# A change to a kernel

A Trainium2 kernel in Tile for eight cores. Each change is traced through the code before it is run; then its result is given, and at the end why.

## The inputs

From the reference program:

~~~python
kernel_name = 'mk_prb_d1_jaxref_r4_faa65b'
~~~

The reference program's inputs, by name, type and shape, before any split over the cores:

~~~text
L0_attn_x: bfloat16 [16, 512, 256]
L0_attn_Wq: bfloat16 [512, 256]
L0_attn_Wkv_down: bfloat16 [64, 256]
L0_attn_Wk_up: bfloat16 [512, 64]
L0_attn_Wv_up: bfloat16 [512, 64]
L0_attn_Wo: bfloat16 [256, 512]
L0_ffn_w_gate: bfloat16 [704, 256]
L0_ffn_w_up: bfloat16 [704, 256]
L0_ffn_w_down: bfloat16 [256, 704]
~~~

## The kernel

This version passes the check below.

~~~python
import concourse.bass as bass
from concourse import mybir
from concourse.kernels.custom_comms.mesh import tile_mesh_allgather_device
from concourse.libnrt import PhysicalAddress, get_dma_mask_from_physical, logical_to_physical_core_id
F32 = mybir.dt.float32
F16 = mybir.dt.float16
BF = mybir.dt.bfloat16
I32 = mybir.dt.int32
U16 = mybir.dt.uint16
A = mybir.AluOpType
AF = mybir.ActivationFunctionType
X = mybir.AxisListType.X
ALL = ("core_a", "core_b", "hbm")
GROUPS = [list(range(8))]
NT = 8
NH = 16
LEAD = 3
MAGIC = 1.5 * 2.0**22
NORM_ON_ACT = range(0, NH, 2)
def input_shard_spec():
    return {
        "L0_attn_x": (ALL, None, None),
        "L0_ffn_w_gate": (("core_a", "core_b"), "hbm"),
        "L0_ffn_w_up": (("core_a", "core_b"), "hbm"),
        "L0_ffn_w_down": (ALL, None),
    }
def gather_on_rank0(tc, cc, recv, out, mine):
    for arm in tc.SwitchCoreId([mybir.EngineType.Pool]):
        me = arm.logical % 8
        phys = [logical_to_physical_core_id(arm.logical - me + r, arm.node_id_4, trn_type="TRN2") for r in range(8)]
        masks = [get_dma_mask_from_physical(p, phys[0]) for p in phys]
        to = PhysicalAddress.from_phys(phys[0])
        cc.remote_dma(out[:, me], mine, remote_sem=recv, pid=to.pnc, routing_id=to.rid, dma_engine_mask=masks[me])
        if me == 0:
            cc.wait_inc(recv, sum(m.bit_count() for m in masks), acquire=[out])
def v16(ap):
    return ap.rearrange("p (b j) -> p b j", j=16)
def ajb(ap):
    return ap.rearrange("p (a j b) -> p a j b", a=4, j=16)
def bc(ap):
    return ap.rearrange("p (a b) -> p a b", a=4)[:, :, None, :].to_broadcast([128, 4, 16, 11])
def fp4_grid(nc, pool, P, F, y, y3, out, scale_bc, tag):
    e = pool.tile([P, F], F32, name="e_" + tag, bufs=2 if tag == "x" else 1)
    nc.vector.tensor_scalar(e[:].bitcast(I32), y.bitcast(I32), 0x7F800000, None, A.bitwise_and)
    nc.vector.tensor_scalar(e[:], e[:], 1.0, MAGIC, A.max, A.mult)
    nc.gpsimd.tensor_tensor(y, y, e[:], A.add)
    nc.gpsimd.tensor_tensor(y, y, e[:], A.subtract)
    nc.gpsimd.tensor_tensor(out, y3, scale_bc, A.mult)
def kernel(tc, ins, outs):
    nc = tc.nc
    out = outs[0]
    x = ins["L0_attn_x"]
    with (
        tc.sbuf_pool(name="const", bufs=1) as cp,
        tc.sbuf_pool(name="work", bufs=2) as wp,
        tc.sbuf_pool(name="pexp", bufs=3) as ep,
        tc.psum_pool(name="psA", bufs=2) as pA,
        tc.psum_pool(name="psB", bufs=3) as pB,
        tc.psum_pool(name="psC", bufs=3) as pC,
        tc.manual_schedule(engines={mybir.EngineType.PE}),
    ):
        xb = cp.tile([128, NT, 256], BF, name="xb")
        xf = x[:, :, :].rearrange("b (t p) d -> p (b t) d", p=128)
        nc.sync.dma_start(out=xb[:, 0:2, :], in_=xf[:, 0:2, :])
        nc.scalar.dma_start(out=xb[:, 2:4, :], in_=xf[:, 2:4, :])
        wkv = cp.tile([64, 256], BF, name="wkv")
        nc.scalar.dma_start(out=wkv[:], in_=ins["L0_attn_Wkv_down"][:, :])
        wk = cp.tile([128, 4, 64], BF, name="wk")
        nc.scalar.dma_start(out=wk[:], in_=ins["L0_attn_Wk_up"][:, :].rearrange("(k p) m -> p k m", p=128))
        wq = cp.tile([128, 4, 256], BF, name="wq")
        nc.scalar.dma_start(out=wq[:], in_=ins["L0_attn_Wq"][:, :].rearrange("(k p) m -> p k m", p=128))
        for i in range(2, 4):
            nc.sync.dma_start(out=xb[:, 2 * i : 2 * i + 2, :], in_=xf[:, 2 * i : 2 * i + 2, :])
        wgu = cp.tile([88, 4, 128], BF, name="wgu")
        nc.sync.dma_start(out=wgu[:, 0:2, :], in_=ins["L0_ffn_w_gate"][:, :].rearrange("(h p) c -> p h c", p=88))
        nc.sync.dma_start(out=wgu[:, 2:4, :], in_=ins["L0_ffn_w_up"][:, :].rearrange("(h p) c -> p h c", p=88))
        wd = cp.tile([32, 704], BF, name="wd")
        nc.sync.dma_start(out=wd[:], in_=ins["L0_ffn_w_down"][:, :])
        wv = cp.tile([128, 4, 64], BF, name="wv")
        nc.sync.dma_start(out=wv[:], in_=ins["L0_attn_Wv_up"][:, :].rearrange("(k p) m -> p k m", p=128))
        wo = cp.tile([128, 2, 512], BF, name="wo")
        nc.sync.dma_start(out=wo[:], in_=ins["L0_attn_Wo"][:, :].rearrange("(k p) m -> p k m", p=128))
        warm = cp.tile([128, 512], BF, name="warm")
        nc.vector.memset(warm[:], 0.0)
        mhalf = cp.tile([128, 4], F32, name="mhalf")
        nc.vector.memset(mhalf[:], -0.5)
        idf = cp.tile([128, 128], F32, name="idf")
        nc.gpsimd.memset(idf[:], 0.0)
        nc.gpsimd.affine_select(
            out=idf[:], in_=idf[:], compare_op=A.not_equal, fill=1.0, base=0,
            pattern=[[-1, 128]], channel_multiplier=1,
        )
        idh = cp.tile([128, 128], F16, name="idh")
        nc.vector.tensor_copy(idh[:], idf[:])
        idb = cp.tile([128, 128], BF, name="idb")
        nc.vector.tensor_copy(idb[:], idf[:])
        LT = [cp.tile([128, 1024], F16, name=f"LT{i}") for i in range(2)]
        QA = [cp.tile([128, 8, 512], F16, name=f"QA{i}") for i in range(2)]
        LR = [slice(0, 64), slice(64, 128)]
        ZR = [slice(64, 128), slice(0, 64)]
        OR = [slice(64, 65), slice(0, 1)]
        for i in range(2):
            eng = (nc.vector, nc.gpsimd)[i]
            eng.memset(LT[i][ZR[i], :], 0.0)
            eng.memset(LT[i][OR[i], :], -1.0)
            for g in (0, 4):
                eng.memset(QA[i][ZR[i], g : g + 4, :], 0.0)
        Ln = cp.tile([128, NT, 65], F16, name="Ln")
        nc.gpsimd.memset(Ln[:, :, 64:65], 1.0)
        def warm_up(n):
            for _ in range(n):
                pwm = pB.tile([128, 512], F32, name="pwm", tag="B")
                nc.tensor.matmul(pwm[:], warm[:, 0:128], warm[:], start=True, stop=True)
        st = cp.tile([128, NT, 6], F32, name="st")
        mv = cp.tile([128, NT, 2], F32, name="mv")
        rstd = cp.tile([128, NT], F32, name="rstd")
        nmean = cp.tile([128, NT], F32, name="nmean")
        xn = cp.tile([128, NT, 256], F16, name="xn")
        xn32 = cp.tile([128, NT, 256], F32, name="xn32")
        xnT = cp.tile([128, 2, 1024], F16, name="xnT")
        def layernorm(hb):
            ts = range(4 * hb, 4 * hb + 4)
            sl = slice(4 * hb, 4 * hb + 4)
            sl = slice(4 * hb, 4 * hb + 4)
            for t in ts:
                nc.vector.bn_stats(st[:, t, :], xb[:, t, :])
                nc.vector.bn_aggr(mv[:, t, :], st[:, t, :])
            nc.vector.tensor_scalar(rstd[:, sl], mv[:, sl, 1], 1e-5, None, A.add)
            nc.gpsimd.tensor_tensor(rstd[:, sl], rstd[:, sl], mhalf[:], A.pow)
            nc.vector.scalar_tensor_tensor(nmean[:, sl], mv[:, sl, 0], -1.0, rstd[:, sl], A.mult, A.mult)
            for t in ts:
                nc.vector.tensor_scalar(xn[:, t, :], xb[:, t, :], mv[:, t, 0:1], rstd[:, t : t + 1], A.subtract, A.mult)
        def xn_transpose(hb):
            ts = range(4 * hb, 4 * hb + 4)
            for k in range(2):
                pt = pC.tile([128, 4, 128], F16, name="pt", tag="C")
                for t in ts:
                    nc.tensor.transpose(pt[:, t - 4 * hb, :], xn[:, t, k * 128 : k * 128 + 128], idh[:])
                nc.scalar.copy(xnT[:, k, hb * 512 : hb * 512 + 512], pt[:].rearrange("p a b -> p (a b)"))
        wkvT = cp.tile([128, 2, 128], F16, name="wkvT")
        Mw = cp.tile([128, 2, 4, 128], F16, name="Mw")
        def weights_qk():
            pw = pC.tile([128, 2, 64], BF, name="pw", tag="C")
            for k in range(2):
                nc.tensor.transpose(pw[:, k, :], wkv[:, k * 128 : k * 128 + 128], idb[0:64, 0:64])
            nc.scalar.copy(wkvT[:, :, 0:64], pw[:])
            nc.scalar.copy(wkvT[:, :, 64:128], pw[:])
            for par in range(2):
                pm = pA.tile([128, 2, 4, 64], F32, name="pm", tag="A")
                for mt in range(2):
                    for pr in range(4):
                        nc.tensor.matmul(
                            pm[:, mt, pr, :],
                            wq[64 * par : 64 * par + 64, pr, mt * 128 : mt * 128 + 128],
                            wk[64 * par : 64 * par + 64, pr, :],
                            start=True, stop=True,
                        )
                nc.scalar.mul(Mw[:, :, :, 64 * par : 64 * par + 64], pm[:], 0.125)
        def latents(b):
            tk = slice(b * 512, b * 512 + 512)
            pl = pA.tile([128, 512], F32, name="pl", tag="A")
            for k in range(2):
                nc.tensor.matmul(pl[:], wkvT[:, k, :], xnT[:, k, tk], start=(k == 0), stop=(k == 1))
            nc.vector.tensor_copy(LT[0][0:64, tk], pl[0:64, :])
            nc.scalar.copy(LT[1][64:128, tk], pl[64:128, :])
        def latents_n(b):
            pn = pA.tile([128, 4, 64], F32, name="pn", tag="A")
            for t in range(4):
                for k in range(2):
                    nc.tensor.matmul(
                        pn[:, t, :], xnT[:, k, (4 * b + t) * 128 : (4 * b + t + 1) * 128], wkvT[:, k, 0:64],
                        start=(k == 0), stop=(k == 1),
                    )
            nc.scalar.copy(Ln[:, 4 * b : 4 * b + 4, 0:64], pn[:])
        def queries(g):
            b, pr = divmod(g, 4)
            pq = pC.tile([128, 512], F32, name="pq", tag="C")
            for k in range(2):
                nc.tensor.matmul(
                    pq[:], Mw[:, k, pr, :], xnT[:, k, b * 512 : b * 512 + 512], start=(k == 0), stop=(k == 1)
                )
            nc.scalar.copy(QA[0][0:64, g, :], pq[0:64, :])
            nc.scalar.copy(QA[1][64:128, g, :], pq[64:128, :])
        def quant_w(w3, P, NB, tag):
            F = NB * 16
            am = wp.tile([P, NB], F32, name="am_" + tag)
            nc.vector.tensor_reduce(am[:], w3, X, A.max, apply_absolute_value=True)
            nc.vector.tensor_scalar(am[:], am[:], 1.0 / 6.0, 1e-12, A.mult, A.max)
            iv = wp.tile([P, NB], F32, name="iv_" + tag)
            nc.vector.reciprocal(iv[:], am[:])
            nc.vector.tensor_scalar(iv[:], iv[:], 1.0 - 2.0**-22, None, A.mult)
            y = wp.tile([P, F], F32, name="y_" + tag, bufs=1)
            nc.gpsimd.tensor_tensor(v16(y[:]), w3, iv[:, :, None].to_broadcast([P, NB, 16]), A.mult)
            return y, am
        wguq = cp.tile([88, 4, 128], F16, name="wguq")
        wdq = cp.tile([32, 704], F16, name="wdq")
        wsend = cp.tile([128, 544], F16, name="wsend")
        wall = cp.tile([128, 8, 544], F16, name="wall")
        def quant_weights():
            nc.gpsimd.memset(wsend[64:128, 512:544], 0.0)
            fl = "p a b -> p (a b)"
            y, am = quant_w(v16(wgu[:].rearrange(fl)), 88, 32, "gu")
            fp4_grid(
                nc, wp, 88, 512, y[:], v16(y[:]), v16(wguq[:].rearrange(fl)), am[:, :, None].to_broadcast([88, 32, 16]), "gu"
            )
            y, am = quant_w(v16(wd[:]), 32, 44, "d")
            fp4_grid(
                nc, wp, 32, 704, y[:], y[:].rearrange("p (a b j) -> p a b j", a=4, j=16),
                wdq[:].rearrange("p (a j b) -> p a b j", a=4, j=16),
                am[:].rearrange("p (a b) -> p a b", a=4)[:, :, :, None].to_broadcast([32, 4, 11, 16]), "d",
            )
        def send_weights():
            pg = pC.tile([128, 4, 88], F16, name="pg", tag="C")
            for i in range(4):
                nc.tensor.transpose(pg[:, i, :], wguq[:, i, :], idh[0:88, 0:88])
            nc.vector.tensor_copy(
                wsend[:, 0:352].rearrange("p (m j b) -> p m j b", m=2, j=16),
                pg[:].rearrange("p a b -> p (a b)").rearrange("p (m b j) -> p m j b", m=2, j=16),
            )
            pd = pC.tile([128, 6, 32], F16, name="pd", tag="C")
            for c in range(6):
                n = 128 if c < 5 else 64
                nc.tensor.transpose(pd[0:n, c, :], wdq[:, c * 128 : c * 128 + n], idh[0:32, 0:32])
            ds = wsend[:, 352:544].rearrange("p (c o) -> p c o", c=6)
            nc.vector.tensor_copy(ds[:, 0:5, :], pd[:, 0:5, :])
            nc.vector.tensor_copy(ds[0:64, 5, :], pd[0:64, 5, :])
            tile_mesh_allgather_device(tc, wall[:], wsend[:], "R p f -> S p R f", replica_groups=GROUPS)
        wak = wall[:].rearrange("p (a k) n -> p a k n", k=2)
        def w_up(m, k, hf):
            return wak[:, 2 * hf : 2 * hf + 2, k, 176 * m : 176 * m + 176]
        def w_down(c):
            return wall[:, :, 352 + 32 * c : 384 + 32 * c]
        woT = cp.tile([128, 4, 256], BF, name="woT")
        BT = cp.tile([128, 4, 256], F16, name="BT")
        def weights_vo(step):
            if step == 0:
                pwo = pC.tile([128, 4, 256], BF, name="pwo", tag="C")
                for dt_ in range(4):
                    for ot in range(2):
                        nc.tensor.transpose(
                            pwo[:, dt_, ot * 128 : ot * 128 + 128], wo[:, ot, dt_ * 128 : dt_ * 128 + 128], idb[:]
                        )
                nc.scalar.copy(woT[:], pwo[:])
                return
            half = step - 1
            pb = pC.tile([128, 2, 256], F32, name="pb", tag="C")
            for par in range(2):
                ps = slice(64 * par, 64 * par + 64)
                for i in range(2):
                    pr = 2 * half + i
                    nc.tensor.matmul(pb[ps, i, :], wv[ps, pr, :], woT[ps, pr, :], start=True, stop=True)
            nc.scalar.copy(BT[:, 2 * half : 2 * half + 2, :], pb[:])
        xq = cp.tile([128, NT, 256], F16, name="xq")
        xqT = cp.tile([128, 2, 1024], F16, name="xqT")
        def normal_x(t2):
            for t in (t2, t2 + 1):
                nc.scalar.activation(
                    xn32[:, t, :], xb[:, t, :], AF.Identity, bias=nmean[:, t : t + 1], scale=rstd[:, t : t + 1]
                )
        def quant_x(t2):
            fl = "p t (b j) -> p (t b) j"
            d3 = xn32[:, t2 : t2 + 2, :].rearrange(fl, j=16)
            am = wp.tile([128, 32], F32, name="am_x")
            nc.vector.tensor_reduce(am[:], d3, X, A.max, apply_absolute_value=True)
            nc.vector.tensor_scalar(am[:], am[:], 1.0 / 6.0, 1e-12, A.mult, A.max)
            iv = wp.tile([128, 32], F32, name="iv_x")
            nc.vector.reciprocal(iv[:], am[:])
            y = wp.tile([128, 512], F32, name="y_x")
            nc.gpsimd.tensor_tensor(v16(y[:]), d3, iv[:, :, None].to_broadcast([128, 32, 16]), A.mult)
            fp4_grid(
                nc, wp, 128, 512, y[:], v16(y[:]), xq[:, t2 : t2 + 2, :].rearrange(fl, j=16),
                am[:, :, None].to_broadcast([128, 32, 16]), "x",
            )
        def xq_transpose(t2):
            px = pC.tile([128, 2, 2, 128], F16, name="px", tag="C")
            for i in range(2):
                for k in range(2):
                    nc.tensor.transpose(px[:, k, i, :], xq[:, t2 + i, k * 128 : k * 128 + 128], idh[:])
            nc.scalar.copy(xqT[:, :, t2 * 128 : t2 * 128 + 256], px[:].rearrange("p k t c -> p k (t c)"))
        On = cp.tile([128, NT, 512], F16, name="On")
        OT = cp.tile([128, 4, 1024], F16, name="OT")
        mcs, PTs, pos_ = {}, {}, {}
        def head(h):
            g, par = divmod(h, 2)
            return g, par, g // 4, g % 4
        def s_max(h, qt):
            g, par, b, pr = head(h)
            if par == 0 and qt == 0:
                mcs[g] = wp.tile([128, 2, 4], F16, name="mc", bufs=3)
            ps = pB.tile([128, 512], F32, name="ps", tag="B")
            nc.tensor.matmul(
                ps[:], QA[par][:, g, qt:512:4], LT[par][:, b * 512 : b * 512 + 512],
                start=True, stop=True,
            )
            nc.vector.tensor_reduce(mcs[g][:, par, qt : qt + 1], ps[:], X, A.max)
            if qt == 3:
                nc.sync.dma_start(out=QA[par][OR[par], g, :], in_=mcs[g][:, par, :])
        def scores(h, kt):
            g, par, b, pr = head(h)
            if kt == 0:
                PTs[h] = ep.tile([128, 4, 512], F16, name="PT")
            sT = pA.tile([128, 512], F32, name="sT", tag="A")
            ks = slice((4 * b + kt) * 128, (4 * b + kt) * 128 + 128)
            nc.tensor.matmul(sT[:], LT[par][:, ks], QA[par][:, g, :], start=True, stop=True)
            nc.scalar.activation(PTs[h][:, kt, :], sT[:], AF.Exp)
        def av(h, qt):
            g, par, b, pr = head(h)
            if qt == 0:
                pos_[h] = pC.tile([128, 4, 65], F32, name="po", tag="C")
            for kt in range(4):
                nc.tensor.matmul(
                    pos_[h][:, qt, :], PTs[h][:, kt, qt * 128 : qt * 128 + 128], Ln[:, 4 * b + kt, :],
                    start=(kt == 0), stop=(kt == 3),
                )
            if qt == 3:
                po = pos_[h]
                rl = wp.tile([128, 4], F32, name="rl")
                nc.vector.reciprocal(rl[:], po[:, :, 64])
                hh = 2 * pr + par
                if h in NORM_ON_ACT:
                    for q in range(4):
                        nc.scalar.mul(On[:, 4 * b + q, hh * 64 : hh * 64 + 64], po[:, q, 0:64], rl[:, q : q + 1])
                else:
                    nc.vector.tensor_tensor(
                        On[:, 4 * b : 4 * b + 4, hh * 64 : hh * 64 + 64], po[:, :, 0:64],
                        rl[:, :, None].to_broadcast([128, 4, 64]), A.mult,
                    )
        def o_transpose(g):
            b, pr = divmod(g, 4)
            pot = pC.tile([128, 4, 128], F16, name="pot", tag="C")
            for qt in range(4):
                nc.tensor.transpose(pot[:, qt, :], On[:, 4 * b + qt, pr * 128 : pr * 128 + 128], idh[:])
            nc.scalar.copy(OT[:, pr, b * 512 : b * 512 + 512], pot[:].rearrange("p a b -> p (a b)"))
        def scores2(s, i):
            qh, h = s // 8, 8 + s % 8
            g, par, b, pr = head(h)
            if i == 0:
                PTs[NH + s] = ep.tile([128, 4, 256], F16, name="PT2")
            pool, tag = (pA, "A") if s < 6 or i == 0 else (pB, "B")
            sT = pool.tile([128, 2, 256], F32, name="sT2", tag=tag)
            for k in range(2):
                ks = slice((4 + 2 * i + k) * 128, (4 + 2 * i + k) * 128 + 128)
                nc.tensor.matmul(
                    sT[:, k, :], LT[par][:, ks], QA[par][:, g, 256 * qh : 256 * qh + 256], start=True, stop=True
                )
            nc.scalar.activation(PTs[NH + s][:, 2 * i : 2 * i + 2, :], sT[:], AF.Exp)
        def av2(s, i):
            qh, hh_ = s // 8, s % 8
            if i == 0:
                pos_[NH + s] = pC.tile([128, 2, 65], F32, name="po2", tag="C")
            po = pos_[NH + s]
            for kt in range(4):
                nc.tensor.matmul(
                    po[:, i, :], PTs[NH + s][:, kt, i * 128 : i * 128 + 128], Ln[:, 4 + kt, :],
                    start=(kt == 0), stop=(kt == 3),
                )
            if i == 1:
                rl = wp.tile([128, 2], F32, name="rl2")
                nc.vector.reciprocal(rl[:], po[:, :, 64])
                t0 = 4 + 2 * qh
                if s % 2 == 0:
                    for q in range(2):
                        nc.scalar.mul(On[:, t0 + q, hh_ * 64 : hh_ * 64 + 64], po[:, q, 0:64], rl[:, q : q + 1])
                else:
                    nc.vector.tensor_tensor(
                        On[:, t0 : t0 + 2, hh_ * 64 : hh_ * 64 + 64], po[:, :, 0:64],
                        rl[:, :, None].to_broadcast([128, 2, 64]), A.mult,
                    )
        def o_transpose2(pr, qh):
            t0 = 4 + 2 * qh
            pot = pC.tile([128, 2, 128], F16, name="pot2", tag="C")
            for q in range(2):
                nc.tensor.transpose(pot[:, q, :], On[:, t0 + q, pr * 128 : pr * 128 + 128], idh[:])
            nc.scalar.copy(OT[:, pr, t0 * 128 : t0 * 128 + 256], pot[:].rearrange("p a b -> p (a b)"))
        hh = cp.tile([128, NT, 704], F16, name="hh")
        mine = cp.tile([128, NT, 256], BF, name="mine")
        acc = cp.tile([128, 2, 256], F32, name="acc")
        hqT_s = {}
        hq_s = [cp.tile([128, 768], BF, name=f"hq{i}") for i in range(3)]
        for i in range(3):
            nc.gpsimd.memset(hq_s[i][:, 704:768], 0.0)
        def ffn_up(t, hf):
            pgu = []
            for m, pool, tag in ((0, pA, "A"), (1, pC, "C")):
                p2 = pool.tile([128, 2, 176], F32, name="p2" + tag, tag=tag)
                for k in range(2):
                    nc.tensor.matmul(
                        p2[:], xqT[:, k, t * 128 : t * 128 + 128], w_up(m, k, hf), start=(k == 0), stop=(k == 1)
                    )
                pgu.append(p2)
            sg = wp.tile([128, 2, 176], F32, name="sg", bufs=3)
            nc.scalar.activation(sg[:], pgu[0][:], AF.Silu)
            nc.vector.scalar_tensor_tensor(
                hh[:, t, 352 * hf : 352 * hf + 352].rearrange("p (a n) -> p a n", a=2),
                sg[:], 2.0**-7, pgu[1][:], A.mult, A.mult,
            )
        def ffn_quant(t):
            h = hh[:, t, :]
            hm = wp.tile([128, 44], F32, name="hm", bufs=3)
            nc.vector.tensor_reduce(hm[:], h.rearrange("p (a j b) -> p a b j", a=4, j=16), X, A.max, apply_absolute_value=True)
            nc.vector.tensor_scalar(hm[:], hm[:], 2.0**21 / 6.0, 1e-12 * 2.0**14, A.mult, A.max)
            hi = wp.tile([128, 44], F32, name="hi", bufs=3)
            nc.vector.reciprocal(hi[:], hm[:])
            hi16 = wp.tile([128, 44], F16, name="hi16", bufs=3)
            nc.vector.tensor_scalar(hi16[:], hi[:], 128.0, 60000.0, A.mult, A.min)
            yh = wp.tile([128, 704], F16, name="yh", bufs=3)
            nc.vector.tensor_tensor(ajb(yh[:]), ajb(h), bc(hi16[:]), A.mult)
            yu = yh[:].bitcast(U16)
            nc.vector.tensor_scalar(yu, yu, 255, None, A.add)
            nc.vector.tensor_scalar(yu, yu, 0xFE00, None, A.bitwise_and)
            nc.gpsimd.tensor_tensor(ajb(hq_s[t % 3][:, 0:704]), ajb(yh[:]), bc(hm[:]), A.mult)
        def hq_transpose(t):
            pht = pC.tile([128, 6, 128], BF, name="pht", tag="C")
            for c in range(6):
                nc.tensor.transpose(pht[:, c, :], hq_s[t % 3][:, c * 128 : c * 128 + 128], idb[:])
            hqT = wp.tile([128, 6, 128], BF, name="hqT")
            if t < 4:
                nc.scalar.copy(hqT[:], pht[:])
            else:
                nc.vector.tensor_copy(hqT[:], pht[:])
            hqT_s[t] = hqT
        def ffn_down(t, prs):
            hqT = hqT_s.pop(t)
            pf = pC.tile([128, 256], F32, name="pf", tag="C")
            nc.tensor.matmul(pf[:], idb[:], xb[:, t, :], start=True, stop=False)
            for pr in prs:
                nc.tensor.matmul(pf[:], OT[:, pr, t * 128 : t * 128 + 128], BT[:, pr, :], start=False, stop=False)
            pf3 = pf[:].rearrange("p (r o) -> p r o", r=8)
            for c in range(6):
                nc.tensor.matmul(pf3, hqT[:, c, :], w_down(c), start=False, stop=(c == 5))
            if len(prs) == 4:
                nc.scalar.copy(mine[:, t, :], pf[:])
            else:
                nc.scalar.copy(acc[:, t - 6, :], pf[:])
        def attn_out(t, prs):
            pf = pC.tile([128, 256], F32, name="pf2", tag="C")
            for pr in prs:
                nc.tensor.matmul(
                    pf[:], OT[:, pr, t * 128 : t * 128 + 128], BT[:, pr, :], start=(pr == prs[0]), stop=(pr == prs[-1])
                )
            nc.vector.tensor_tensor(mine[:, t, :], pf[:], acc[:, t - 6, :], A.add)
        of = out[:, :, :].rearrange("(r b) (t p) d -> p r b t d", r=8, p=128)
        CH = ((0, 2), (2, 2), (4, 2), (6, 1), (7, 1))
        evs = {t0: cp.tile([128, 8, n, 256], BF, name=f"every{t0}") for t0, n in CH}
        def clear_out():
            for e in evs.values():
                nc.gpsimd.memset(e[:].bitcast(F32), 0.0)
        def send_out(i):
            t0, n = CH[i]
            gather_on_rank0(tc, cc, cc.sems[i], evs[t0][:], mine[:, t0 : t0 + n, :])
            for t in range(n):
                nc.sync.dma_start(out=of[:, :, t0 // 4, t0 % 4 + t, :], in_=evs[t0][:, :, t, :])
        due, clock = [], [0]
        def later(n, f, *a):
            due.append((clock[0] + n, f, a))
        def tick():
            now = [d for d in due if d[0] <= clock[0]]
            due[:] = [d for d in due if d[0] > clock[0]]
            for _, f, a in now:
                f(*a)
            clock[0] += 1
        def head_av(h, qt):
            av(h, qt)
            if qt == 3 and h % 2 == 1:
                later(4, o_transpose, h // 2)
        def unit_av(s, i):
            av2(s, i)
            if i == 1 and s % 2 == 1:
                later(4 if s < 15 else 1, o_transpose2, s % 8 // 2, s // 8)
        warm_up(14)
        weights_qk()
        layernorm(0)
        xn_transpose(0)
        latents(0)
        queries(0)
        maxes = [(h, qt) for h in range(NH) for qt in range(4)]
        def next_max(n=1):
            for _ in range(n):
                if maxes:
                    s_max(*maxes.pop(0))
        next_max(4)
        queries(1)
        latents_n(0)
        next_max(4)
        for n in range(LEAD - 2):
            if n % 2 == 0:
                queries(2 + n // 2)
            next_max(4)
        layernorm(1)
        later(0, queries, 2 + (LEAD - 1) // 2)
        if LEAD < 4:
            later(7, queries, 3)
        later(1, quant_weights)
        later(5, xn_transpose, 1)
        later(9, latents, 1)
        later(10, latents_n, 1)
        for n in range(4):
            later(12 + 4 * n, queries, 4 + n)
            later((10, 13, 17, 21)[n], normal_x, 2 * n)
            later((10, 13, 17, 21)[n], quant_x, 2 * n)
            later(20 + 4 * n, xq_transpose, 2 * n)
        later(11, send_weights)
        for n in range(3):
            later((14, 18, 19)[n], weights_vo, n)
        for h in range(8):
            for i in range(4):
                scores(h, i)
                next_max()
                if i == 3:
                    for qt in range(4):
                        later(2 + qt, head_av, h, qt)
                tick()
        clear_out()
        for t in range(NT):
            for hf in range(2):
                ffn_up(t, hf)
                if hf == 1:
                    next_max()
                tick()
        base = clock[0]
        with tc.collective(replica_groups=GROUPS, shared_outs=[e[:] for e in evs.values()], sems=len(CH)) as cc:
            for t in range(NT):
                q = max(0, 3 * t - 2)
                later(q, ffn_quant, t)
                later(q + 6, hq_transpose, t)
                d = (9, 12, 15, 18, 23, 24, 27, 31)[t]
                later(d, ffn_down, t, range((4, 4, 4, 4, 4, 4, 1, 2)[t]))
                if t in (1, 3, 5):
                    later(d + 1, send_out, t // 2)
            for s in range(16):
                for i in range(2):
                    scores2(s, i)
                    next_max(1 if s >= 4 else 2)
                    if i == 1:
                        for q in range(2):
                            later(2 + q, unit_av, s, q)
                    tick()
            while due:
                tick()
            for t in (6, 7):
                attn_out(t, range(1 if t == 6 else 2, 4))
                send_out(t - 3)
~~~

## The check

Each version is built for the chip and then run in the instruction-level simulator with its race detector on. The run must end, and the outputs must be finite and agree with the reference within bounds. A version can fail by a data race, a semaphore race, a deadlock, NaN or inf, wrong values, a read of memory that it has not written, or a refusal by the build. The simulator fills memory that was never written with NaN and refuses most reads of bytes that still belong to an earlier tile. Tile gives a tile its slot at its first write; tiles of one tag take their slots in the order in which the code first writes them, while other ready work may be reordered; a deadlock over slots is found when the kernel is built.

## Change 1, to the kernel above

~~~diff
--- before.py
+++ after.py
@@ -14,7 +14,9 @@
 GROUPS = [list(range(8))]
 NT = 8
 NH = 16
-LEAD = 3
+LEAD = 2
+ET = mybir.EngineType
+MANUAL = {ET.PE, ET.DVE, ET.Activation, ET.Pool}
 MAGIC = 1.5 * 2.0**22
 NORM_ON_ACT = range(0, NH, 2)
 def input_shard_spec():
@@ -39,12 +41,12 @@
     return ap.rearrange("p (a j b) -> p a j b", a=4, j=16)
 def bc(ap):
     return ap.rearrange("p (a b) -> p a b", a=4)[:, :, None, :].to_broadcast([128, 4, 16, 11])
-def fp4_grid(nc, pool, P, F, y, y3, out, scale_bc, tag):
-    e = pool.tile([P, F], F32, name="e_" + tag, bufs=2 if tag == "x" else 1)
-    nc.vector.tensor_scalar(e[:].bitcast(I32), y.bitcast(I32), 0x7F800000, None, A.bitwise_and)
-    nc.vector.tensor_scalar(e[:], e[:], 1.0, MAGIC, A.max, A.mult)
-    nc.gpsimd.tensor_tensor(y, y, e[:], A.add)
-    nc.gpsimd.tensor_tensor(y, y, e[:], A.subtract)
+def fp4_exponent(nc, y, e):
+    nc.vector.tensor_scalar(e.bitcast(I32), y.bitcast(I32), 0x7F800000, None, A.bitwise_and)
+    nc.vector.tensor_scalar(e, e, 1.0, MAGIC, A.max, A.mult)
+def fp4_grid(nc, y, e, y3, out, scale_bc):
+    nc.gpsimd.tensor_tensor(y, y, e, A.add)
+    nc.gpsimd.tensor_tensor(y, y, e, A.subtract)
     nc.gpsimd.tensor_tensor(out, y3, scale_bc, A.mult)
 def kernel(tc, ins, outs):
     nc = tc.nc
@@ -57,8 +59,17 @@
         tc.psum_pool(name="psA", bufs=2) as pA,
         tc.psum_pool(name="psB", bufs=3) as pB,
         tc.psum_pool(name="psC", bufs=3) as pC,
-        tc.manual_schedule(engines={mybir.EngineType.PE}),
+        tc.manual_schedule(engines=MANUAL),
     ):
+        due, clock = [], [0]
+        def later(n, f, *a):
+            due.append((clock[0] + n, f, a))
+        def tick():
+            now = [d for d in due if d[0] <= clock[0]]
+            due[:] = [d for d in due if d[0] > clock[0]]
+            for _, f, a in now:
+                f(*a)
+            clock[0] += 1
         xb = cp.tile([128, NT, 256], BF, name="xb")
         xf = x[:, :, :].rearrange("b (t p) d -> p (b t) d", p=128)
         nc.sync.dma_start(out=xb[:, 0:2, :], in_=xf[:, 0:2, :])
@@ -91,9 +102,9 @@
             pattern=[[-1, 128]], channel_multiplier=1,
         )
         idh = cp.tile([128, 128], F16, name="idh")
-        nc.vector.tensor_copy(idh[:], idf[:])
         idb = cp.tile([128, 128], BF, name="idb")
-        nc.vector.tensor_copy(idb[:], idf[:])
+        dummy = cp.tile([128, 4], F32, name="dummy")
+        nc.scalar.activation(dummy[:], mhalf[:], AF.Exp)
         LT = [cp.tile([128, 1024], F16, name=f"LT{i}") for i in range(2)]
         QA = [cp.tile([128, 8, 512], F16, name=f"QA{i}") for i in range(2)]
         LR = [slice(0, 64), slice(64, 128)]
@@ -118,18 +129,18 @@
         xn = cp.tile([128, NT, 256], F16, name="xn")
         xn32 = cp.tile([128, NT, 256], F32, name="xn32")
         xnT = cp.tile([128, 2, 1024], F16, name="xnT")
-        def layernorm(hb):
-            ts = range(4 * hb, 4 * hb + 4)
+        def ln_stats(t):
+            nc.vector.bn_stats(st[:, t, :], xb[:, t, :])
+            nc.vector.bn_aggr(mv[:, t, :], st[:, t, :])
+        def ln_rstd(hb):
             sl = slice(4 * hb, 4 * hb + 4)
-            sl = slice(4 * hb, 4 * hb + 4)
-            for t in ts:
-                nc.vector.bn_stats(st[:, t, :], xb[:, t, :])
-                nc.vector.bn_aggr(mv[:, t, :], st[:, t, :])
             nc.vector.tensor_scalar(rstd[:, sl], mv[:, sl, 1], 1e-5, None, A.add)
             nc.gpsimd.tensor_tensor(rstd[:, sl], rstd[:, sl], mhalf[:], A.pow)
+        def ln_xn(t):
+            nc.vector.tensor_scalar(xn[:, t, :], xb[:, t, :], mv[:, t, 0:1], rstd[:, t : t + 1], A.subtract, A.mult)
+        def ln_nmean(hb):
+            sl = slice(4 * hb, 4 * hb + 4)
             nc.vector.scalar_tensor_tensor(nmean[:, sl], mv[:, sl, 0], -1.0, rstd[:, sl], A.mult, A.mult)
-            for t in ts:
-                nc.vector.tensor_scalar(xn[:, t, :], xb[:, t, :], mv[:, t, 0:1], rstd[:, t : t + 1], A.subtract, A.mult)
         def xn_transpose(hb):
             ts = range(4 * hb, 4 * hb + 4)
             for k in range(2):
@@ -181,35 +192,49 @@
                 )
             nc.scalar.copy(QA[0][0:64, g, :], pq[0:64, :])
             nc.scalar.copy(QA[1][64:128, g, :], pq[64:128, :])
-        def quant_w(w3, P, NB, tag):
-            F = NB * 16
-            am = wp.tile([P, NB], F32, name="am_" + tag)
-            nc.vector.tensor_reduce(am[:], w3, X, A.max, apply_absolute_value=True)
-            nc.vector.tensor_scalar(am[:], am[:], 1.0 / 6.0, 1e-12, A.mult, A.max)
-            iv = wp.tile([P, NB], F32, name="iv_" + tag)
-            nc.vector.reciprocal(iv[:], am[:])
-            nc.vector.tensor_scalar(iv[:], iv[:], 1.0 - 2.0**-22, None, A.mult)
-            y = wp.tile([P, F], F32, name="y_" + tag, bufs=1)
-            nc.gpsimd.tensor_tensor(v16(y[:]), w3, iv[:, :, None].to_broadcast([P, NB, 16]), A.mult)
-            return y, am
         wguq = cp.tile([88, 4, 128], F16, name="wguq")
         wdq = cp.tile([32, 704], F16, name="wdq")
         wsend = cp.tile([128, 544], F16, name="wsend")
         wall = cp.tile([128, 8, 544], F16, name="wall")
-        def quant_weights():
-            nc.gpsimd.memset(wsend[64:128, 512:544], 0.0)
-            fl = "p a b -> p (a b)"
-            y, am = quant_w(v16(wgu[:].rearrange(fl)), 88, 32, "gu")
-            fp4_grid(
-                nc, wp, 88, 512, y[:], v16(y[:]), v16(wguq[:].rearrange(fl)), am[:, :, None].to_broadcast([88, 32, 16]), "gu"
-            )
-            y, am = quant_w(v16(wd[:]), 32, 44, "d")
-            fp4_grid(
-                nc, wp, 32, 704, y[:], y[:].rearrange("p (a b j) -> p a b j", a=4, j=16),
-                wdq[:].rearrange("p (a j b) -> p a b j", a=4, j=16),
-                am[:].rearrange("p (a b) -> p a b", a=4)[:, :, :, None].to_broadcast([32, 4, 11, 16]), "d",
-            )
-        def send_weights():
+        nc.gpsimd.memset(wsend[64:128, 512:544], 0.0)
+        wspec = {
+            "gu": (88, 32, wgu[:].rearrange("p a b -> p (a b)")),
+            "d": (32, 44, wd[:]),
+        }
+        wst = {}
+        for tag, (P, NB, _) in wspec.items():
+            F = NB * 16
+            wst[tag] = [
+                cp.tile([P, n], F32, name=f"w{i}_{tag}") for i, n in enumerate((NB, NB, F, F))
+            ]
+        def wq_scale(tag):
+            P, NB, w = wspec[tag]
+            am = wst[tag][0]
+            nc.vector.tensor_reduce(am[:], v16(w), X, A.max, apply_absolute_value=True)
+        def wq_inv(tag):
+            am, iv, _, _ = wst[tag]
+            nc.vector.tensor_scalar(am[:], am[:], 1.0 / 6.0, 1e-12, A.mult, A.max)
+            nc.vector.reciprocal(iv[:], am[:])
+        def wq_ratio(tag):
+            P, NB, w = wspec[tag]
+            am, iv, y, _ = wst[tag]
+            nc.vector.tensor_scalar(iv[:], iv[:], 1.0 - 2.0**-22, None, A.mult)
+            nc.gpsimd.tensor_tensor(v16(y[:]), v16(w), iv[:, :, None].to_broadcast([P, NB, 16]), A.mult)
+        def wq_grid(tag):
+            am, _, y, e = wst[tag]
+            fp4_exponent(nc, y[:], e[:])
+            if tag == "gu":
+                fp4_grid(
+                    nc, y[:], e[:], v16(y[:]), v16(wguq[:].rearrange("p a b -> p (a b)")),
+                    am[:, :, None].to_broadcast([88, 32, 16]),
+                )
+            else:
+                fp4_grid(
+                    nc, y[:], e[:], y[:].rearrange("p (a b j) -> p a b j", a=4, j=16),
+                    wdq[:].rearrange("p (a j b) -> p a b j", a=4, j=16),
+                    am[:].rearrange("p (a b) -> p a b", a=4)[:, :, :, None].to_broadcast([32, 4, 11, 16]),
+                )
+        def send_gu():
             pg = pC.tile([128, 4, 88], F16, name="pg", tag="C")
             for i in range(4):
                 nc.tensor.transpose(pg[:, i, :], wguq[:, i, :], idh[0:88, 0:88])
@@ -217,6 +242,7 @@
                 wsend[:, 0:352].rearrange("p (m j b) -> p m j b", m=2, j=16),
                 pg[:].rearrange("p a b -> p (a b)").rearrange("p (m b j) -> p m j b", m=2, j=16),
             )
+        def send_d():
             pd = pC.tile([128, 6, 32], F16, name="pd", tag="C")
             for c in range(6):
                 n = 128 if c < 5 else 64
@@ -224,6 +250,8 @@
             ds = wsend[:, 352:544].rearrange("p (c o) -> p c o", c=6)
             nc.vector.tensor_copy(ds[:, 0:5, :], pd[:, 0:5, :])
             nc.vector.tensor_copy(ds[0:64, 5, :], pd[0:64, 5, :])
+            later(1, send_all)
+        def send_all():
             tile_mesh_allgather_device(tc, wall[:], wsend[:], "R p f -> S p R f", replica_groups=GROUPS)
         wak = wall[:].rearrange("p (a k) n -> p a k n", k=2)
         def w_up(m, k, hf):
@@ -257,20 +285,29 @@
                 nc.scalar.activation(
                     xn32[:, t, :], xb[:, t, :], AF.Identity, bias=nmean[:, t : t + 1], scale=rstd[:, t : t + 1]
                 )
+        fl = "p t (b j) -> p (t b) j"
         def quant_x(t2):
-            fl = "p t (b j) -> p (t b) j"
             d3 = xn32[:, t2 : t2 + 2, :].rearrange(fl, j=16)
             am = wp.tile([128, 32], F32, name="am_x")
             nc.vector.tensor_reduce(am[:], d3, X, A.max, apply_absolute_value=True)
+            later(1, quant_x1, t2, d3, am)
+        def quant_x1(t2, d3, am):
             nc.vector.tensor_scalar(am[:], am[:], 1.0 / 6.0, 1e-12, A.mult, A.max)
+            later(1, quant_x2, t2, d3, am)
+        def quant_x2(t2, d3, am):
             iv = wp.tile([128, 32], F32, name="iv_x")
             nc.vector.reciprocal(iv[:], am[:])
             y = wp.tile([128, 512], F32, name="y_x")
             nc.gpsimd.tensor_tensor(v16(y[:]), d3, iv[:, :, None].to_broadcast([128, 32, 16]), A.mult)
+            later(3, quant_x3, t2, am, y)
+        def quant_x3(t2, am, y):
+            e = wp.tile([128, 512], F32, name="e_x")
+            fp4_exponent(nc, y[:], e[:])
             fp4_grid(
-                nc, wp, 128, 512, y[:], v16(y[:]), xq[:, t2 : t2 + 2, :].rearrange(fl, j=16),
-                am[:, :, None].to_broadcast([128, 32, 16]), "x",
+                nc, y[:], e[:], v16(y[:]), xq[:, t2 : t2 + 2, :].rearrange(fl, j=16),
+                am[:, :, None].to_broadcast([128, 32, 16]),
             )
+            later(6, xq_transpose, t2)
         def xq_transpose(t2):
             px = pC.tile([128, 2, 2, 128], F16, name="px", tag="C")
             for i in range(2):
@@ -289,9 +326,10 @@
                 mcs[g] = wp.tile([128, 2, 4], F16, name="mc", bufs=3)
             ps = pB.tile([128, 512], F32, name="ps", tag="B")
             nc.tensor.matmul(
-                ps[:], QA[par][:, g, qt:512:4], LT[par][:, b * 512 : b * 512 + 512],
-                start=True, stop=True,
+                ps[:], QA[par][:, g, qt:512:4], LT[par][:, b * 512 : b * 512 + 512], start=True, stop=True
             )
+            return g, par, qt, ps
+        def s_max_reduce(g, par, qt, ps):
             nc.vector.tensor_reduce(mcs[g][:, par, qt : qt + 1], ps[:], X, A.max)
             if qt == 3:
                 nc.sync.dma_start(out=QA[par][OR[par], g, :], in_=mcs[g][:, par, :])
@@ -313,18 +351,23 @@
                     start=(kt == 0), stop=(kt == 3),
                 )
             if qt == 3:
-                po = pos_[h]
                 rl = wp.tile([128, 4], F32, name="rl")
-                nc.vector.reciprocal(rl[:], po[:, :, 64])
-                hh = 2 * pr + par
-                if h in NORM_ON_ACT:
-                    for q in range(4):
-                        nc.scalar.mul(On[:, 4 * b + q, hh * 64 : hh * 64 + 64], po[:, q, 0:64], rl[:, q : q + 1])
-                else:
-                    nc.vector.tensor_tensor(
-                        On[:, 4 * b : 4 * b + 4, hh * 64 : hh * 64 + 64], po[:, :, 0:64],
-                        rl[:, :, None].to_broadcast([128, 4, 64]), A.mult,
-                    )
+                nc.vector.reciprocal(rl[:], pos_[h][:, :, 64])
+                later(1, norm, h, rl)
+        def norm(h, rl):
+            g, par, b, pr = head(h)
+            po = pos_[h]
+            hh = 2 * pr + par
+            if h in NORM_ON_ACT:
+                for q in range(4):
+                    nc.scalar.mul(On[:, 4 * b + q, hh * 64 : hh * 64 + 64], po[:, q, 0:64], rl[:, q : q + 1])
+            else:
+                nc.vector.tensor_tensor(
+                    On[:, 4 * b : 4 * b + 4, hh * 64 : hh * 64 + 64], po[:, :, 0:64],
+                    rl[:, :, None].to_broadcast([128, 4, 64]), A.mult,
+                )
+            if h % 2 == 1:
+                later(2, o_transpose, h // 2)
         def o_transpose(g):
             b, pr = divmod(g, 4)
             pot = pC.tile([128, 4, 128], F16, name="pot", tag="C")
@@ -357,15 +400,20 @@
             if i == 1:
                 rl = wp.tile([128, 2], F32, name="rl2")
                 nc.vector.reciprocal(rl[:], po[:, :, 64])
-                t0 = 4 + 2 * qh
-                if s % 2 == 0:
-                    for q in range(2):
-                        nc.scalar.mul(On[:, t0 + q, hh_ * 64 : hh_ * 64 + 64], po[:, q, 0:64], rl[:, q : q + 1])
-                else:
-                    nc.vector.tensor_tensor(
-                        On[:, t0 : t0 + 2, hh_ * 64 : hh_ * 64 + 64], po[:, :, 0:64],
-                        rl[:, :, None].to_broadcast([128, 2, 64]), A.mult,
-                    )
+                later(1, norm2, s, rl)
+        def norm2(s, rl):
+            qh, hh_ = s // 8, s % 8
+            po = pos_[NH + s]
+            t0 = 4 + 2 * qh
+            if s % 2 == 0:
+                for q in range(2):
+                    nc.scalar.mul(On[:, t0 + q, hh_ * 64 : hh_ * 64 + 64], po[:, q, 0:64], rl[:, q : q + 1])
+            else:
+                nc.vector.tensor_tensor(
+                    On[:, t0 : t0 + 2, hh_ * 64 : hh_ * 64 + 64], po[:, :, 0:64],
+                    rl[:, :, None].to_broadcast([128, 2, 64]), A.mult,
+                )
+                later(2, o_transpose2, s % 8 // 2, qh)
         def o_transpose2(pr, qh):
             t0 = 4 + 2 * qh
             pot = pC.tile([128, 2, 128], F16, name="pot2", tag="C")
@@ -390,21 +438,30 @@
                 pgu.append(p2)
             sg = wp.tile([128, 2, 176], F32, name="sg", bufs=3)
             nc.scalar.activation(sg[:], pgu[0][:], AF.Silu)
+            later(1, ffn_h, t, hf, sg, pgu)
+        def ffn_h(t, hf, sg, pgu):
             nc.vector.scalar_tensor_tensor(
                 hh[:, t, 352 * hf : 352 * hf + 352].rearrange("p (a n) -> p a n", a=2),
                 sg[:], 2.0**-7, pgu[1][:], A.mult, A.mult,
             )
         def ffn_quant(t):
-            h = hh[:, t, :]
             hm = wp.tile([128, 44], F32, name="hm", bufs=3)
-            nc.vector.tensor_reduce(hm[:], h.rearrange("p (a j b) -> p a b j", a=4, j=16), X, A.max, apply_absolute_value=True)
+            nc.vector.tensor_reduce(
+                hm[:], hh[:, t, :].rearrange("p (a j b) -> p a b j", a=4, j=16), X, A.max, apply_absolute_value=True
+            )
+            later(1, ffn_quant1, t, hm)
+        def ffn_quant1(t, hm):
             nc.vector.tensor_scalar(hm[:], hm[:], 2.0**21 / 6.0, 1e-12 * 2.0**14, A.mult, A.max)
             hi = wp.tile([128, 44], F32, name="hi", bufs=3)
             nc.vector.reciprocal(hi[:], hm[:])
+            later(1, ffn_quant2, t, hm, hi)
+        def ffn_quant2(t, hm, hi):
             hi16 = wp.tile([128, 44], F16, name="hi16", bufs=3)
             nc.vector.tensor_scalar(hi16[:], hi[:], 128.0, 60000.0, A.mult, A.min)
             yh = wp.tile([128, 704], F16, name="yh", bufs=3)
-            nc.vector.tensor_tensor(ajb(yh[:]), ajb(h), bc(hi16[:]), A.mult)
+            nc.vector.tensor_tensor(ajb(yh[:]), ajb(hh[:, t, :]), bc(hi16[:]), A.mult)
+            later(1, ffn_quant3, t, hm, yh)
+        def ffn_quant3(t, hm, yh):
             yu = yh[:].bitcast(U16)
             nc.vector.tensor_scalar(yu, yu, 255, None, A.add)
             nc.vector.tensor_scalar(yu, yu, 0xFE00, None, A.bitwise_and)
@@ -414,7 +471,7 @@
             for c in range(6):
                 nc.tensor.transpose(pht[:, c, :], hq_s[t % 3][:, c * 128 : c * 128 + 128], idb[:])
             hqT = wp.tile([128, 6, 128], BF, name="hqT")
-            if t < 4:
+            if t < 5:
                 nc.scalar.copy(hqT[:], pht[:])
             else:
                 nc.vector.tensor_copy(hqT[:], pht[:])
@@ -450,91 +507,105 @@
             gather_on_rank0(tc, cc, cc.sems[i], evs[t0][:], mine[:, t0 : t0 + n, :])
             for t in range(n):
                 nc.sync.dma_start(out=of[:, :, t0 // 4, t0 % 4 + t, :], in_=evs[t0][:, :, t, :])
-        due, clock = [], [0]
-        def later(n, f, *a):
-            due.append((clock[0] + n, f, a))
-        def tick():
-            now = [d for d in due if d[0] <= clock[0]]
-            due[:] = [d for d in due if d[0] > clock[0]]
-            for _, f, a in now:
-                f(*a)
-            clock[0] += 1
-        def head_av(h, qt):
-            av(h, qt)
-            if qt == 3 and h % 2 == 1:
-                later(4, o_transpose, h // 2)
-        def unit_av(s, i):
-            av2(s, i)
-            if i == 1 and s % 2 == 1:
-                later(4 if s < 15 else 1, o_transpose2, s % 8 // 2, s // 8)
-        warm_up(14)
+        maxes = [(h, qt) for h in range(NH) for qt in range(4)]
+        pend = []
+        def next_max(n=1):
+            for _ in range(n):
+                if maxes:
+                    pend.append(s_max(*maxes.pop(0)))
+        def reduce_max(n=2):
+            for _ in range(n):
+                if pend:
+                    s_max_reduce(*pend.pop(0))
+        warm_up(12)
         weights_qk()
-        layernorm(0)
+        warm_up(4)
+        for t in range(4):
+            ln_stats(t)
+        ln_rstd(0)
+        nc.vector.tensor_copy(idh[:], idf[:])
+        nc.vector.tensor_copy(idb[:], idf[:])
+        for t in range(4):
+            ln_xn(t)
         xn_transpose(0)
         latents(0)
         queries(0)
-        maxes = [(h, qt) for h in range(NH) for qt in range(4)]
-        def next_max(n=1):
-            for _ in range(n):
-                if maxes:
-                    s_max(*maxes.pop(0))
-        next_max(4)
+        next_max(3)
+        ln_stats(4)
         queries(1)
+        reduce_max(1)
+        next_max(1)
         latents_n(0)
-        next_max(4)
-        for n in range(LEAD - 2):
-            if n % 2 == 0:
-                queries(2 + n // 2)
-            next_max(4)
-        layernorm(1)
-        later(0, queries, 2 + (LEAD - 1) // 2)
-        if LEAD < 4:
-            later(7, queries, 3)
-        later(1, quant_weights)
-        later(5, xn_transpose, 1)
-        later(9, latents, 1)
-        later(10, latents_n, 1)
+        reduce_max(1)
+        next_max(1)
+        reduce_max(1)
+        next_max(1)
+        reduce_max(1)
+        next_max(1)
+        for t in range(5, 8):
+            later(t - 5, ln_stats, t)
+        later(3, ln_rstd, 1)
+        later(0, wq_scale, "gu")
+        later(1, wq_inv, "gu")
+        later(2, wq_ratio, "gu")
+        later(1, wq_scale, "d")
+        later(2, wq_inv, "d")
+        later(3, wq_ratio, "d")
+        later(6, wq_grid, "gu")
+        later(8, wq_grid, "d")
+        for t in range(4, 8):
+            later(5 + (t - 4) // 2, ln_xn, t)
+        later(7, ln_nmean, 0)
+        later(7, ln_nmean, 1)
+        later(0, queries, 2)
+        later(4, queries, 3)
+        later(8, xn_transpose, 1)
+        later(11, latents, 1)
+        later(12, latents_n, 1)
         for n in range(4):
-            later(12 + 4 * n, queries, 4 + n)
-            later((10, 13, 17, 21)[n], normal_x, 2 * n)
-            later((10, 13, 17, 21)[n], quant_x, 2 * n)
-            later(20 + 4 * n, xq_transpose, 2 * n)
-        later(11, send_weights)
+            later(13 + 4 * n, queries, 4 + n)
+            later((8, 12, 16, 20)[n], normal_x, 2 * n)
+            later((10, 14, 18, 22)[n], quant_x, 2 * n)
+        later(13, send_gu)
+        later(16, send_d)
         for n in range(3):
-            later((14, 18, 19)[n], weights_vo, n)
+            later((22, 24, 26)[n], weights_vo, n)
         for h in range(8):
             for i in range(4):
                 scores(h, i)
-                next_max()
+                reduce_max()
                 if i == 3:
                     for qt in range(4):
-                        later(2 + qt, head_av, h, qt)
+                        later(2 + qt, av, h, qt)
                 tick()
-        clear_out()
+                next_max()
+        later(4, clear_out)
         for t in range(NT):
             for hf in range(2):
                 ffn_up(t, hf)
-                if hf == 1:
+                reduce_max()
+                tick()
+                if (2 * t + hf) % 4 != 3:
                     next_max()
-                tick()
         base = clock[0]
         with tc.collective(replica_groups=GROUPS, shared_outs=[e[:] for e in evs.values()], sems=len(CH)) as cc:
             for t in range(NT):
-                q = max(0, 3 * t - 2)
+                q = max(1, 3 * t - 2)
                 later(q, ffn_quant, t)
-                later(q + 6, hq_transpose, t)
-                d = (9, 12, 15, 18, 23, 24, 27, 31)[t]
+                later(q + 7, hq_transpose, t)
+                d = (10, 12, 15, 18, 23, 24, 27, 31)[t]
                 later(d, ffn_down, t, range((4, 4, 4, 4, 4, 4, 1, 2)[t]))
                 if t in (1, 3, 5):
                     later(d + 1, send_out, t // 2)
             for s in range(16):
                 for i in range(2):
                     scores2(s, i)
-                    next_max(1 if s >= 4 else 2)
+                    reduce_max()
                     if i == 1:
                         for q in range(2):
-                            later(2 + q, unit_av, s, q)
+                            later(2 + q, av2, s, q)
                     tick()
+                    next_max()
             while due:
                 tick()
             for t in (6, 7):
~~~

### Trace

1. The hunks, in order.
   - Constants: `LEAD = 2`; `MANUAL` adds DVE, Activation and Pool to the engines kept in code order.
   - `fp4_grid` is split into `fp4_exponent` and `fp4_grid`.
   - `due`, `later` and `tick` move to the top.
   - The copies into `idh` and `idb` leave the setup; a `dummy` Exp enters.
   - `layernorm` splits into `ln_stats`, `ln_rstd`, `ln_xn`, `ln_nmean`.
   - Weight quantising moves to `cp` tiles (`wst`) and is staged; `send_weights` becomes `send_gu`, `send_d`, `send_all`.
   - `quant_x`, the head normalisation, `ffn_up` and `ffn_quant` are staged with `later`.
   - `s_max` returns its PSUM tile and `s_max_reduce` comes later, through `pend`.
   - The hqT copy uses ACT for `t < 5`.
   - The main sequence is rewritten, with the `idh` and `idb` copies placed inside it.

2. Tag "B", three slots. Does a score tile ever need a fourth? `next_max(3)` fills three. Each of the four `reduce_max(1)` calls frees one before a `next_max(1)`, so 7 are issued, 4 reduced, and `pend` holds 3. Trip 0 reduces 2 and issues index 7; trip 1 reduces 6 and 7 and issues 8. From then on at most one tile is pending. At s = 6, i = 1, `sT2` from `pB` meets at most one pending tile. Three slots are enough.

3. Does each head's max row arrive before its scores? Before the loop indices 0 to 3 are reduced, which is head 0. At trip k (k ≥ 1) reduction reaches k+6, so before trip 4h it reaches 4h+5, past the needed 4h+3. The second half: 39 issued after 32 trips, 12 more in the FFN loop (u%4 ≠ 3), so 51. Unit trip v issues 51+v, reduced at v+1. Head 15 needs index 63, issued at v=12, reduced at v=13, and `scores2(7, 0)` is trip 14. Every row is written in time.

4. Tag "C", three slots, with `po` and `p2C` held longer. `av(h, qt)` runs at T = 4h+5+qt and `norm(h)` at 4h+9, after `av(h+1, 0)` of the same tick, so two `po` tiles overlap briefly. The tight tick is T=33. Live are `po` of head 6, `p2C` of u=0 and of u=1. `xq_transpose(6)` (22+5+6 = 33) then asks for a fourth, and `av(7, 0)` follows it. PE waits. The release of u=0's `p2C` is `ffn_h` on DVE; it depends on a Silu already issued and on nothing PE still owes, and no DVE instruction ahead of it waits on `px`. DVE can run it, `px` gets its slot, the ACT copy frees it, then `po` of head 7 follows. `norm(6)` on ACT is behind the `px` copy but is not needed for that. No cycle shows. At T=39 `pot` meets two `p2C` tiles, three in all.

5. Other deferred tiles. `am_x` starts at T=10, 14, 18, 22 and ends five later, so two are live, with two buffers. `PT` spans 4h to 4h+8, so three are live at `scores(h+2, 0)`, with three buffers. `PT2` spans 2s to 2s+4, again three.

6. Layernorm inputs. `ln_stats` 5 to 7 run at T=0 to 2, `ln_rstd(1)` at 3, `ln_xn` at 5 and 6, `ln_nmean` at 7, `normal_x` at 8, `xn_transpose(1)` at 8, `latents` at 11, `queries(4)` at 13. All follow their writers. `dummy` reads `mhalf`, set by the memset above it.

7. Who writes `idb` and `idh` before their first read? The setup now has only:
   `idb = cp.tile([128, 128], BF, name="idb")`
   The sole writer is `nc.vector.tensor_copy(idb[:], idf[:])` in the main sequence. That sequence runs:
   `warm_up(12)`
   `weights_qk()`
   `warm_up(4)`
   four `ln_stats`, `ln_rstd(0)`, then the two copies.
   Inside `weights_qk` the first statement after the tile is `nc.tensor.transpose(pw[:, k, :], wkv[:, k * 128 : k * 128 + 128], idb[0:64, 0:64])`. So the read of `idb` is traced before any write.

8. Could something reorder the copy ahead of the read? `weights_qk` is called directly, not through `later`, so its instructions are traced at that point. Dependencies follow traced order, so the later copy is a write after a read: it is ordered behind the transposes. PE order is manual too, so the two transposes stay ahead of the second `warm_up`. No earlier statement writes `idb`: the memset and `affine_select` fill `idf`, a different tile. A tile takes its slot at its first write, so at the transposes `idb` has neither slot nor data.

9. What the read would feed: the Trainium skill's TensorE page states that a transpose is a matmul with data and identity as operands, `out = in.T @ identity`. Without an identity `pw` is meaningless, and it goes into `wkvT`, then into both latents. Nothing later rewrites `wkvT`.

10. `idh`: its first reader is `xn_transpose(0)`, after both copies, so it is sound. Weight path: `wq_grid` for "gu" at T=6 and "d" at T=8, `send_gu` at 13, `send_d` at 16, `send_all` at 17, and `w_up` first reads `wall` at T=32. In order.

11. Weighing. The slot counts, max rows and stage times close; the squeeze at T=33 is only a possible stall. The read of `idb` in `weights_qk` before its only write is certain on every schedule and comes at the start of the kernel. It should be met as a read of memory never written, either when the read finds a tile with no written data or when the NaN fill would appear. A less likely form is that the build reports the slotless tile as a deadlock or refuses it. Forecast: failure by an unwritten read.

Verdict before the run: it reads memory that it has not written, or goes out of bounds (chance of passing: 3 in 100).

### Result

The version read memory that it had not written, or went out of bounds.

~~~text
concourse.bass_interp.WorkerFailure: Worker process crashed during simulation: 1 (exit code 1), 2 (exit code 1), 3 (exit code 1), 4 (exit code 1), 5 (exit code 1), 7 (exit code 1), 8 (exit code 1)
Worker 1 raised RuntimeError: Attempt to read data for sbuf tensor idb_144 (id: 18) accessed memory that's uninitialized
(The other workers' errors are in this exception's `raised`, and on stderr.)
~~~

## Trying a fix

Step 7 found it: the message's uninitialized SBUF tensor `idb_144` is the `idb` tile that `weights_qk()` reads ahead of its sole write. The copy into `idb` must precede that call; `idh` may stay, its first reader being `xn_transpose(0)`.

~~~diff
--- before.py
+++ after.py
@@ -519,4 +519,5 @@
                     s_max_reduce(*pend.pop(0))
         warm_up(12)
+        nc.vector.tensor_copy(idb[:], idf[:])
         weights_qk()
         warm_up(4)
@@ -525,5 +526,4 @@
         ln_rstd(0)
         nc.vector.tensor_copy(idh[:], idf[:])
-        nc.vector.tensor_copy(idb[:], idf[:])
         for t in range(4):
             ln_xn(t)
~~~

The transposes now depend on a traced copy that writes all of `idb`. DVE waits there for `idf`, which Pool fills early without needing a later DVE instruction, so no cycle arises. No tile is added and the space total is unchanged. The staged stages, max rows and hqT buffers also follow their writers; what remains is a later fault that the crash hid, such as a race. Chance of passing: 87 in 100.

The patched version passed the check.

The pass confirms that `idb` now gets its data before the transposes, and that no race was hidden behind the crash; the patched version was not run on a chip. The patch cures the fault. It gives up a part of the change: DVE's `ln_stats` calls now follow a copy that waits for `idf`, while the `idh` copy keeps its new place. The setup would also have served for `idb`.

## Why change 1 failed

The deciding rule, that a transpose's read of its identity must follow a write of those bytes, comes from the check and the message. In the passing kernel the setup copy, right after `idf` is built, protected the same transposes.

A chip would compute wrong values too (not run): the Trainium skill's TensorE page gives a transpose as `out = in.T @ identity`, so stale bytes in `idb` would spoil `wkvT` and, through it, the latents.

The trace in hindsight. The forecast before the first run was right. Step 7 decided it, by asking who writes `idb` before `weights_qk` reads it; step 8 closed the escape through reordering.

The recounts hold: 7 maxima issued and 4 reduced before the loop, 39 issued after 32 trips, 51 after the FFN loop, index 63 reduced at trip 13, `xq_transpose(6)` at T=33.

One half-sentence is loose for the run, in step 8: "`idb` has neither slot nor data". The simulator read a placed sbuf tensor, so there only the data was missing. That also settles step 11's doubt about a build refusal or a slot deadlock.

Step 4's squeeze at T=33 stands unchanged in the patched version, which passed, so it was no deadlock.

To carry over. When a change moves the write of a constant, such as an identity, out of the setup and into a hand-ordered sequence, find every reader of that tile and check that the first one, including those inside directly called helpers, is traced after the write.
